# A change to a kernel

A Trainium2 kernel in raw Bass. Each change is traced through the code before it is run; then its result is given, and at the end why.

## The inputs

The reference program's inputs, by name, type and shape:

~~~text
x: float32 [8, 64, 512]
ctx_2048: float32 [8, 1601, 512]
L0_xattn_ln_w: float32 [512]
L0_xattn_ln_b: float32 [512]
L0_xattn_wq: float32 [2048, 512]
L0_xattn_wq_scale: float32 []
L0_xattn_q_in_scale: float32 [512]
L0_xattn_wqx: float32 [2048, 512]
L0_xattn_wqx_scale: float32 []
L0_xattn_qx_in_scale: float32 [512]
L0_xattn_wk: float32 [1024, 512]
L0_xattn_wk_scale: float32 []
L0_xattn_k_in_scale: float32 [512]
L0_xattn_wv: float32 [1024, 512]
L0_xattn_wv_scale: float32 []
L0_xattn_v_in_scale: float32 [512]
L0_xattn_w_kv_x: float32 [2048, 512]
L0_xattn_qln_w: float32 [128]
L0_xattn_qln_b: float32 [128]
L0_xattn_kln_w: float32 [128]
L0_xattn_kln_b: float32 [128]
L0_xattn_qxln_w: float32 [128]
L0_xattn_qxln_b: float32 [128]
L0_xattn_kxln_w: float32 [128]
L0_xattn_kxln_b: float32 [128]
L0_xattn_wproj: float32 [512, 4096]
L0_xattn_proj_w_scale: float32 []
L0_xattn_proj_in_scale: float32 []
L0_xattn_proj_smooth: float32 [4096]
L0_attn_gamma: float32 [512]
L0_attn_beta: float32 [512]
L0_attn_W1: float32 [128, 512]
L0_attn_b1: float32 [128]
L0_attn_W2: float32 [64, 128]
L0_attn_b2: float32 [64]
L0_attn_W3: float32 [1, 64]
L0_attn_b3: float32 [1]
L0_attn_Wqkv: float32 [192, 512]
L0_attn_bqkv: float32 [192]
L0_attn_Wout: float32 [512, 64]
L0_attn_bout: float32 [512]
L0_ffn_w1: float32 [2048, 512]
L0_ffn_b1: float32 [2048]
L0_ffn_w2: float32 [512, 2048]
L0_ffn_b2: float32 [512]
~~~

## The kernel

This version passes the check below. Parts that the changes do not touch are left out, as marked.

~~~python
from contextlib import ExitStack
import concourse.bass as bass
from concourse import mybir
P = 128
F32 = mybir.dt.float32
F32R = mybir.dt.float32r
BF16 = mybir.dt.bfloat16
FP8 = mybir.dt.float8e4
ALU = mybir.AluOpType
ACT = mybir.ActivationFunctionType
AX = mybir.AxisListType
EPS = 1e-5
SCALE = float(P) ** -0.5
ds = bass.ds
def cross_attention(nc, sems, ctx_t, ctx_n, q_dram, row_dram, wk_dram, wv_dram, rstd_dram, out_dram, ident_dram):
    B, SK, E = ctx_n.shape
    KP = ctx_t.shape[3]
    G = q_dram.shape[1]
    C = E // P
    NT = -(-SK // P)
    LAST = SK - (NT - 1) * P
    NG = -(-NT // 4)
    THIRD = KP // 3
    CH = [(0, 402), (402, 400), (802, 400), (1202, 400)]
    T0 = 3 * C
    PIECES = T0 + NT
    RING = 5
    assert KP % 6 == 0 and KP == CH[-1][0] + CH[-1][1] and PIECES % RING == 0 and G % 2 == 0
    NSTEP = B * G
    PE, DVE, ACT_, POOL, SP = nc.tensor, nc.vector, nc.scalar, nc.gpsimd, nc.sync
    with ExitStack() as stack:
        def sb(name, shape, dt=F32):
            return stack.enter_context(nc.sbuf_tensor(name, shape, dt))
        def ps(name, shape):
            return stack.enter_context(nc.psum_tensor(name, shape, F32))
        def sem(name):
            return sems.enter_context(nc.semaphore(name))
# ... lines 38 to 108 left out
        def wait(eng, s, value):
            if not (isinstance(value, int) and value <= 0):
                eng.wait_ge(s, value)
                if not isinstance(value, int) and eng in (SP, POOL):
                    eng.sem_inc(s_carry[eng], 1)
        def hi_engine(k):
            return ACT_
        def lo_engine(k):
            return DVE
        def upto(engine_of, eng, k):
            return sum(engine_of(i) is eng for i in range(k + 1))
        def wait_split(eng, b, k):
            for who, s in s_lo.items():
                wait(eng, s, b * upto(lo_engine, who, PIECES - 1) + upto(lo_engine, who, k))
        def load_piece(b, k):
            bb, kk = (b, k - RING) if k >= RING else (b - 1, k - RING + PIECES)
            who = lo_engine(kk)
            wait(SP, s_lo[who], bb * upto(lo_engine, who, PIECES - 1) + upto(lo_engine, who, kk))
            if k < T0:
                third, c = divmod(k, C)
                src, dst = ctx_t[b, c, :, third * THIRD:(third + 1) * THIRD], stage[:, k % RING, :]
            else:
                t = k - T0
                rows = P if t < NT - 1 else LAST
                src, dst = ctx_n[b, t * P:t * P + rows, :], stage[0:rows, k % RING, 0:E]
            SP.dma_start(dst, src).then_inc(s_stage[k % RING], 16)
        def load_wk(n, g):
            wait(SP, s_wk, n)
            SP.dma_start(wk_raw[:], wk_dram[:, g, :, :]).then_inc(s_wkin, 16)
        def load_wv(n, g):
            wait(SP, s_wv, n)
            SP.dma_start(wv_raw[:], wv_dram[:, :, g * P:(g + 1) * P]).then_inc(s_wvin, 16)
        def load_q(n, b, g):
            wait(SP, s_q, n - 1)
            wait(SP, s_bias, n - 1)
            SP.dma_start(q_raw[:, g % 2, 0:P], q_dram[b, g, :, :]).then_inc(s_qin[g % 2], 16)
            SP.dma_start(q_raw[:, g % 2, P:P + 1], row_dram[b, g, :].rearrange("(r a) -> r a", a=1)).then_inc(s_qin[g % 2], 16)
# ... lines 146 to 167 left out
        def split_wk(n, g):
            wait(POOL, s_wkin, 16 * (n + 1))
            wait(POOL, s_kx, 4 * (n - 1))
            POOL.tensor_scalar(wk_hi[:, g % 2, :, :], wk_raw[:], 1.0, None, ALU.mult).then_inc(s_wkh, 1)
            wait(POOL, s_wkh, n + 1)
            POOL.tensor_tensor(wk_lo[:, g % 2, :, :], wk_raw[:], wk_hi[:, g % 2, :, :].bitcast(F32),
                               ALU.subtract).then_inc(s_wk, 1)
        def split_wv(n):
            wait(POOL, s_wvin, 16 * (n + 1))
            wait(POOL, s_o, n)
            POOL.tensor_copy(wv_hi[:], wv_raw[:]).then_inc(s_wvh, 1)
            wait(POOL, s_wvh, n + 1)
            POOL.tensor_tensor(wv_lo[:], wv_raw[:], wv_hi[:].bitcast(F32), ALU.subtract).then_inc(s_wv, 1)
        def split_q(n, b, g):
            nth = b * (G // 2) + g // 2 + 1
            wait(POOL, s_qin[g % 2], 32 * nth)
            wait(POOL, s_sc, 4 * n)
            q = q_raw[:, g % 2, 0:P]
            POOL.tensor_copy(q_hi[:], q).then_inc(s_qh, 1)
            wait(POOL, s_qh, n + 1)
            POOL.tensor_tensor(q_lo[:], q, q_hi[:].bitcast(F32), ALU.subtract).then_inc(s_q, 1)
# ... lines 189 to 218 left out
        def c_par(j):
            return j % 2
# ... lines 221 to 233 left out
        def key_rstd(n, b, g):
            wait(ACT_, s_ssqe, 4 * (n + 1))
            wait(ACT_, s_var, n)
            ACT_.dma_start(ssq_col[:], ssq_row[0:1, :]).then_inc(s_col, 16)
            wait(POOL, s_col, 16 * (n + 1))
            wait(POOL, s_pow, n)
            POOL.tensor_scalar(var_col[:], ssq_col[:], EPS, None, ALU.add).then_inc(s_var, 1)
            wait(POOL, s_var, n + 1)
            wait(POOL, s_rst, 16 * n)
            POOL.tensor_tensor(rstd_col[:], var_col[:], minus_half[:], ALU.pow).then_inc(s_pow, 1)
            wait(POOL, s_pow, n + 1)
            POOL.dma_start(rstd_dram[b, g, :].rearrange("(p t) -> p t", p=P), rstd_col[:]).then_inc(s_rst, 16)
        def spread_rstd(n, b, g):
            wait(SP, s_rst, 16 * (n + 1))
            wait(SP, s_ttr, 4 * n)
            SP.dma_start(rstd_bc[:], rstd_dram[b, g, 0:KP].partition_broadcast(P)).then_inc(s_bc, 16)
        def scores(n, g, j):
# ... lines 251 to 266 left out
            DVE.tensor_tensor_reduce(prob[:, c0:c0 + v], sc_ps[:, c_par(j), 0:v], rstd_bc[:, c0:c0 + v],
                                     1.0, -3.0e38, ALU.mult, ALU.max, chunk_max[:, j:j + 1]).then_inc(s_ttr, 1)
        def softmax_bias(n, g):
            row_term = q_raw[:, g % 2, P:P + 1]
            wait(DVE, s_ttr, 4 * (n + 1))
            wait(DVE, s_q, n + 1)
            DVE.tensor_reduce(row_max[:], chunk_max[:], AX.X, ALU.max).then_inc(s_max, 1)
            wait(DVE, s_max, n + 1)
            DVE.tensor_scalar(neg_bias[:], row_max[:], row_term, -SCALE, ALU.add, ALU.mult).then_inc(s_neg, 1)
            wait(DVE, s_neg, n + 1)
            wait(DVE, s_exp, n)
            DVE.scalar_tensor_tensor(exp_bias[:], row_term, SCALE, neg_bias[:], ALU.mult,
                                     ALU.add).then_inc(s_bias, 1)
        def exponentials(n):
            wait(ACT_, s_bias, n + 1)
            wait(ACT_, s_inv, n)
            ACT_.activation(prob[:, 0:SK], prob[:, 0:SK], ACT.Exp, bias=exp_bias[:, 0:1], scale=SCALE,
                            accum_out=row_sum[:]).then_inc(s_exp, 1)
        def tiles(t):
            return range(4 * t, min(4 * t + 4, NT))
# ... lines 287 to 320 left out
        def value_norm(n):
            wait(DVE, s_exp, n + 1)
            wait(DVE, s_ue, n)
            DVE.reciprocal(inv_sum[:], row_sum[:]).then_inc(s_inv, 1)
            wait(ACT_, s_inv, n + 1)
            wait(ACT_, s_u, NG * (n + 1))
            wait(ACT_, s_utr, n)
            ACT_.activation(u_sb[:], u_ps[:], ACT.Copy, scale=inv_sum[:, 0:1]).then_inc(s_ue, 1)
        def value_t(n):
            wait(PE, s_ue, n + 1)
            wait(PE, s_ptl, NG * n + 3)
            for i in range(C):
                mm = PE.transpose(t_ps[:, 0, i * P:(i + 1) * P], u_sb[:, i * P:(i + 1) * P], ident[:])
            mm.then_inc(s_utr, 1)
            src = t_ps[:, 0, :].rearrange("p (i r) -> p i r", i=C)
            wait(ACT_, s_utr, n + 1)
            wait(ACT_, s_o, n)
            ACT_.activation(ut_hi[:], src, ACT.Copy).then_inc(s_uth, 1)
            wait(DVE, s_uth, n + 1)
            DVE.tensor_tensor(ut_lo[:], src, ut_hi[:].bitcast(F32), ALU.subtract).then_inc(s_utl, 1)
        def output(n, b, g):
# ... lines 342 to 353 left out
            S = P // 2
# ... lines 355 to 375 left out
            def refill(place):
                for _ in range(min(at.get(place, 0), len(left))):
                    kk = left.pop(0)
                    split_piece(whose, kk)
                    if kk + RING < PIECES:
                        load_piece(whose, kk + RING)
# ... lines 382 to 474 left out
class Line:
    def __init__(self, nc, stack, n_dma=32):
        self.of = {e: stack.enter_context(nc.semaphore(f"line_{n}")) for n, e in
                   (("pe", nc.tensor), ("dve", nc.vector), ("act", nc.scalar), ("pool", nc.gpsimd))}
        self.count = {e: 0 for e in self.of}
        self.dma_sems = [stack.enter_context(nc.semaphore(f"line_dma{i}")) for i in range(n_dma)]
        self.dma_count = [0] * n_dma
        self.n_dma = 0
        self.met = {}
    def did(self, eng, ins):
        self.count[eng] += 1
        ins.then_inc(self.of[eng], 1)
        return self.of[eng], self.count[eng]
    def need(self, eng, *marks):
        for mark in marks:
            if mark is None:
                continue
            s, v = mark
            if self.met.get((eng, s), 0) < v:
                eng.wait_ge(s, v)
                self.met[eng, s] = v
    def dma(self, queue, out, in_, *marks):
        i = self.n_dma % len(self.dma_sems)
        self.n_dma += 1
        s = self.dma_sems[i]
        self.need(queue, *marks)
        if self.dma_count[i]:
            self.need(queue, (s, 16 * self.dma_count[i]))
        self.dma_count[i] += 1
        queue.dma_start(out, in_).then_inc(s, 16)
        return s, 16 * self.dma_count[i]
    def drain(self, *queues):
        for q in queues:
            for s, n in zip(self.dma_sems, self.dma_count):
                if n:
                    self.need(q, (s, 16 * n))
COLS = {}
N_COLS = 0
# ... lines 513 to 518 left out
ROWS = {}
N_ROWS = 0
for _name, _n in (("bout", 512), ("ffn_b2", 512), ("bv", 64), ("wq_scale", 1), ("wqx_scale", 1),
                  ("wk_scale", 1), ("wv_scale", 1), ("proj_w_scale", 1), ("proj_in_scale", 1), ("b3", 1)):
    ROWS[_name] = (N_ROWS, N_ROWS + _n)
    N_ROWS += _n
class Tokens:
    def __init__(self, nc, line, stack, dram, tag):
        self.nc, self.line, self.dram = nc, line, dram
        sb = lambda name, shape, dt=F32: stack.enter_context(nc.sbuf_tensor(f"{name}_{tag}", shape, dt))
        self.cols = sb("cols", [P, N_COLS])
        self.rows = sb("rows", [P, N_ROWS])
        self.ident = sb("ident", [P, P])
        self.const = [line.dma(nc.sync, self.cols[:], dram["cols"]),
                      line.dma(nc.sync, self.rows[:], dram["rows"][0, :].partition_broadcast(P)),
                      line.dma(nc.sync, self.ident[:], dram["ident"])]
        self.minus_half = sb("minus_half_t", [P, 4])
        line.need(nc.gpsimd, line.did(nc.gpsimd, nc.gpsimd.memset(self.minus_half[:], -0.5)))
    def col(self, name, i=0):
        a = COLS[name][0] + i
        return self.cols[:, a:a + 1]
    def row(self, name):
        a, b = ROWS[name]
        return self.rows[:, a:b]
    def layernorm(self, pool, src, dst, mark):
        nc, line = self.nc, self.line
        stats, mv, ve, rstd = pool
        V, G = nc.vector, nc.gpsimd
# ... lines 547 to 551 left out
        line.need(G, m)
        m = line.did(G, G.tensor_scalar(ve[:], mv[:, :, 1], EPS, None, ALU.add))
        line.need(G, m)
        m = line.did(G, G.tensor_tensor(rstd[:], ve[:], self.minus_half[:], ALU.pow))
        line.need(V, m)
        for t in range(4):
            m = line.did(V, V.tensor_scalar(dst[:, t, :], src[:, t, :], mv[:, t, 0:1], rstd[:, t:t + 1],
                                            ALU.subtract, ALU.mult))
        return m
    def norm_pool(self, stack, tag):
        sb = lambda name, shape: stack.enter_context(self.nc.sbuf_tensor(f"{name}_{tag}", shape, F32))
        return sb("stats", [P, 4, 6]), sb("mv", [P, 4, 2]), sb("ve", [P, 4]), sb("rstd", [P, 4])
    def to_features(self, src, dst, banks, mark, scale=None, shift=None):
        nc, line = self.nc, self.line
# ... lines 566 to 582 left out
    def quantize_steps(self, tmp, src, recip, dst, dst_free, *marks):
        nc, line = self.nc, self.line
        V, A = nc.vector, nc.scalar
        t1, t2, c2, a8, h8, g8, d = tmp
        line.need(V, *marks)
        for c in range(4):
            m = line.did(V, V.tensor_scalar(t1[:, c, :], src[:, c, :], recip[:, c:c + 1], 448.0, ALU.mult, ALU.min))
        line.need(V, m)
        m2 = line.did(V, V.tensor_scalar(t2[:], t1[:], -448.0, None, ALU.max))
# ... lines 592 to 603 left out
        line.need(V, m, dst_free)
        yield line.did(V, V.scalar_tensor_tensor(dst[:], d[:], 2.0, a8[:], ALU.mult, ALU.add))
    def quant_tmp(self, stack, tag):
        sb = lambda name, dt: stack.enter_context(self.nc.sbuf_tensor(f"{name}_{tag}", [P, 4, 512], dt))
        return (sb("t1", F32), sb("t2", BF16), sb("c2", BF16), sb("a8", FP8), sb("h8", FP8), sb("g8", FP8),
                sb("d", BF16))
def project_tokens(nc, line, tk):
    dram = tk.dram
    PE, V, A, G, SP = nc.tensor, nc.vector, nc.scalar, nc.gpsimd, nc.sync
    need, did, dma = line.need, line.did, line.dma
    with ExitStack() as stack:
        sb = lambda name, shape, dt=F32: stack.enter_context(nc.sbuf_tensor(name, shape, dt))
        ps = lambda name, shape: stack.enter_context(nc.psum_tensor(name, shape, F32))
# ... lines 617 to 626 left out
        with ExitStack() as inner:
            x_sb = inner.enter_context(nc.sbuf_tensor("x_a", [P, 4, 512], F32))
            x1 = inner.enter_context(nc.sbuf_tensor("x1_a", [P, 4, 512], F32))
# ... lines 630 to 637 left out
            for i, s in enumerate(("wq_scale", "wqx_scale", "wk_scale", "wv_scale")):
                m_sc = did(V, V.tensor_scalar(w_sc[:, 4 * i:4 * i + 4], tk.cols[:, a + 4 * i:a + 4 * i + 4],
                                              tk.row(s), None, ALU.mult))
            need(V, m_sc, m_ln)
            need(A, m_sc)
# ... lines 643 to 662 left out
        def load_block(n):
            w, _, _, _, i = blocks[n]
            landed[n] = dma(SP, w_raw[:, n % 2, :, :],
                            dram[w].rearrange("(c p) o -> p c o", p=P)[:, :, 512 * i:512 * i + 512], used_raw[n % 2])
# ... lines 667 to 675 left out
        def quantize(n):
            w, sc, head, kind, blk = blocks[n]
            if sc in quant_of:
                return
            slot = len(quant_of) % 2
            quant_of[sc] = None
            for m in tk.quantize_steps(tmp, lnT, recip[:, 4 * sc:4 * sc + 4], xq[:, slot, :, :], xq_free[slot]):
                quant_of[sc] = (slot, m)
                yield m
        def weights_high(n, c):
            r, sc = n % 2, blocks[n][1]
            e = G if c == 3 else A
            scale = w_sc[:, 4 * sc + c:4 * sc + c + 1]
            need(e, landed[n], used_w[r])
            if e is G:
                ins = G.tensor_scalar(w_hi[:, r, c, :], w_raw[:, r, c, :], scale, None, ALU.mult)
            else:
                ins = A.activation(w_hi[:, r, c, :], w_raw[:, r, c, :], ACT.Copy, scale=scale)
            split[n, c] = did(e, ins)
        def weights_low(n, c):
            r, sc = n % 2, blocks[n][1]
            need(V, landed[n], used_w[r], split[n, c])
            split[n] = used_raw[r] = did(V, V.scalar_tensor_tensor(
                w_lo[:, r, c, :], w_raw[:, r, c, :], w_sc[:, 4 * sc + c:4 * sc + c + 1],
                w_hi[:, r, c, :].bitcast(F32), ALU.mult, ALU.subtract))
            if c == 3 and n + 2 < len(blocks):
                load_block(n + 2)
        def product(i):
# ... lines 704 to 727 left out
            need(G, m)
            need(G, did(G, G.tensor_scalar(ve[:, u, :], mv[:, u, :, 1], EPS, None, ALU.add)))
            at[i] = did(G, G.tensor_tensor(rstd[:, u, :], ve[:, u, :], tk.minus_half[:], ALU.pow))
        def normalise(i):
# ... lines 732 to 736 left out
            m = did(V, V.scalar_tensor_tensor(shift[:, u, :], mv[:, u, :, 0], -1.0, rstd[:, u, :],
                                              ALU.mult, ALU.mult))
            need(A, m, qn_free[u])
            for h in range(4):
# ... lines 741 to 743 left out
        def turn(i):
# ... lines 745 to 768 left out
            if eng is V:
                ins = V.tensor_scalar(dst, src, tk.col(kind + "ln_w"), tk.col(kind + "ln_b"), ALU.mult, ALU.add)
            else:
                ins = A.activation(dst, src, ACT.Identity, scale=tk.col(kind + "ln_w"), bias=tk.col(kind + "ln_b"))
# ... lines 773 to 781 left out
        def store_row_terms(blk):
# ... lines 783 to 795 left out
            prev_qx[-1] = m
            rows_stored[:] = [dma(SP, dram["row_cross"][:, 2 * blk:2 * blk + 2, :].rearrange("b g r -> g b r").unsqueeze(0),
                                  row_sb[:].rearrange("o g (b r) -> o g b r", b=8), *row_free)]
        items = 4 * len(blocks)
# ... lines 800 to 805 left out
        flat = raw.rearrange("p (k d) -> p k d", d=P)
        need(V, did(V, V.tensor_reduce(mean[:], flat, AX.X, ALU.add)))
        m = did(V, V.tensor_scalar(neg[:], mean[:], 1.0 / P, None, ALU.mult))
        need(G, m)
        m = did(G, G.tensor_tensor(flat, flat, neg[:].unsqueeze(2).broadcast_to([P, 32, P]), ALU.subtract))
        centred = [dma(SP, dram["wk_c"][:, :, c, :], raw[:, 1024 * c:1024 * c + 1024].rearrange("p (g d) -> p g d", d=P), m)
                   for c in range(4)]
# ... lines 813 to 830 left out
        m_t = (at[A], at[V])
        m_v = at["v"]
        need(V, at["rows"], *qn_free)
        prob, probT = w_raw[:, 0, 0:2, :], w_raw[:, 0, 2:4, :]
# ... lines 835 to 839 left out
        o_sb = sb("o_s", [P, 2, 512])
        need(PE, *m_t, m_v)
        p_free, pt_free, o_free, p_ready, s_ready = [None] * 2, [None] * 2, [None] * 2, {}, {}
        units = [(t, gh) for t in range(4) for gh in range(2)]
        def scores(i):
            t, gh = units[i]
            u, bank = i % 2, mm_ps[:, i % 2, :]
            need(PE, mm_free[u])
            for gi in range(4):
                g = 4 * gh + gi
                for b2 in range(2):
                    tok = slice(t * P + b2 * 64, t * P + b2 * 64 + 64)
                    ins = PE.matmul(bank[:, (2 * gi + b2) * 64:(2 * gi + b2 + 1) * 64], qT[:, g, 2 * t + b2, :],
                                    kT[:, g, tok], start=True, stop=True)
            s_ready[i] = did(PE, ins)
        def less_maximum(i):
            u = i % 2
            s3 = mm_ps[:, u, :].rearrange("p (k j) -> p k j", j=64)
            need(V, s_ready[i], p_free[u])
            need(V, did(V, V.tensor_reduce(mx[:, u, :], s3, AX.X, ALU.max)))
            mm_free[u] = did(V, V.tensor_tensor(prob[:, u, :].rearrange("p (k j) -> p k j", j=64), s3,
                                                mx[:, u, :].unsqueeze(2).broadcast_to([P, 8, 64]), ALU.subtract))
        def exponentials(i):
            u = i % 2
            need(A, mm_free[u])
            p_ready[i] = did(A, A.activation(prob[:, u, :], prob[:, u, :], ACT.Exp, scale=SCALE))
        def normalise_sum(i):
            u = i % 2
            p3 = prob[:, u, :].rearrange("p (k j) -> p k j", j=64)
            need(V, p_ready[i])
            need(V, did(V, V.tensor_reduce(sm[:, u, :], p3, AX.X, ALU.add)))
            need(V, did(V, V.reciprocal(inv[:, u, :], sm[:, u, :])))
            p_ready[i] = did(V, V.tensor_tensor(p3, p3, inv[:, u, :].unsqueeze(2).broadcast_to([P, 8, 64]), ALU.mult))
        def mix(i):
            t, gh = units[i]
            u = i % 2
            need(PE, p_ready[i], tr_free[u])
            for gi in range(4):
                ins = PE.transpose(tr_ps[:, u, gi * P:(gi + 1) * P], prob[:, u, gi * P:(gi + 1) * P], tk.ident[:])
            m = p_free[u] = did(PE, ins)
            need(A, m, pt_free[u])
            m = tr_free[u] = did(A, A.activation(probT[:, u, :], tr_ps[:, u, :], ACT.Copy))
            if i < 7:
                exponentials(i + 1)
            need(PE, m, mm_free[2], mm_free[3])
            for gi in range(4):
                g = 4 * gh + gi
                for b2 in range(2):
                    half_rows = slice(64 * b2, 64 * b2 + 64)
                    ins = PE.matmul(mm_ps[:, 2 + b2, gi * P:(gi + 1) * P],
                                    v_sb[half_rows, t, g * P:(g + 1) * P],
                                    probT[half_rows, u, gi * P:(gi + 1) * P], start=True, stop=True)
            m = pt_free[u] = did(PE, ins)
            for b2, e in enumerate((V, A)):
                need(e, m, o_free[b2])
                if e is V:
                    ins = V.tensor_copy(o_sb[:, b2, :], mm_ps[:, 2 + b2, :])
                else:
                    ins = A.activation(o_sb[:, b2, :], mm_ps[:, 2 + b2, :], ACT.Copy)
                m_o = mm_free[2 + b2] = did(e, ins)
                tok = slice(t * P + b2 * 64, t * P + b2 * 64 + 64)
                o_free[b2] = dma(SP, dram["cat"][8 * gh:8 * gh + 8, :, tok].rearrange("f d s -> d f s"),
                                 o_sb[:, b2, :].rearrange("d (f s) -> d f s", s=64), m_o)
        scores(0)
        less_maximum(0)
        exponentials(0)
        for i in range(8):
            if i < 7:
                scores(i + 1)
            normalise_sum(i)
            if i < 7:
                less_maximum(i + 1)
            mix(i)
        line.drain(SP)
def project_out(nc, line, tk, x2, w1_raw):
    dram = tk.dram
    PE, V, A, G, SP = nc.tensor, nc.vector, nc.scalar, nc.gpsimd, nc.sync
    need, did, dma = line.need, line.did, line.dma
    with ExitStack() as stack:
        sb = lambda name, shape, dt=F32: stack.enter_context(nc.sbuf_tensor(name, shape, dt))
        acc = stack.enter_context(nc.psum_tensor("acc_ps", [P, 4, 512], F32))
        x_sb = sb("x_c", [P, 4, 512])
        recip = sb("recip_c", [P, 32])
        psc = sb("psc", [P, 1])
        raw = sb("cat_raw", [P, 2, 4, 512])
        w_raw = sb("wp_raw", [P, 2, 4, 512])
        catq = sb("catq", [P, 2, 4, 512], F32R)
        w_hi = sb("wp_hi", [P, 2, 4, 512], F32R)
        w_lo = sb("wp_lo", [P, 2, 4, 512], F32R)
        tmp = [tk.quant_tmp(stack, "c0"), tk.quant_tmp(stack, "c1")]
        m_x = dma(SP, x_sb[:], dram["x"].rearrange("(t p) e -> p t e", p=P))
        a = COLS["smooth"][0]
        m_r = did(V, V.reciprocal(recip[:], tk.cols[:, a:a + 32]))
        m_p = did(V, V.tensor_tensor(psc[:], tk.row("proj_in_scale"), tk.row("proj_w_scale"), ALU.mult))
        free, raw_in, w_in, steps = [None] * 2, {}, {}, {}
        def load_heads(n, *marks):
            raw_in[n] = dma(SP, raw[:, n % 2, :, :],
                            dram["cat"][4 * n:4 * n + 4, :, :].rearrange("f d s -> d f s"), *marks)
        def load_weights(n, *marks):
            w_in[n] = dma(SP, w_raw[:, n % 2, :, :],
                          dram["wprojT"][512 * n:512 * n + 512, :].rearrange("(f d) o -> d f o", d=P), *marks)
        def start(n):
            r = n % 2
            steps[n] = tk.quantize_steps(tmp[r], raw[:, r, :, :], recip[:, 4 * n:4 * n + 4], catq[:, r, :, :],
                                         free[r], raw_in[n], m_r)
            m = next(steps[n])
            if n + 2 < 8:
                load_heads(n + 2, m)
        for n in range(2):
            load_heads(n)
            load_weights(n)
        start(0)
        for n in range(8):
            r = n % 2
            need(A, w_in[n], free[r])
            m = did(A, A.activation(w_hi[:, r, :, :], w_raw[:, r, :, :], ACT.Copy))
            need(G, m, w_in[n], free[r])
            m_w = did(G, G.tensor_tensor(w_lo[:, r, :, :], w_raw[:, r, :, :], w_hi[:, r, :, :].bitcast(F32), ALU.subtract))
            if n + 1 < 8:
                start(n + 1)
            *_, m_q = steps[n]
            if n + 2 < 8:
                load_weights(n + 2, m_w)
            if n == 2:
                landed = load_ternary(line, SP, dram["ffn_w1T"], w1_raw)
            need(PE, m_q, m_w)
            for t in range(4):
                for f in range(4):
                    for part in (w_hi, w_lo):
                        ins = PE.matmul(acc[:, t, :], catq[:, r, f, t * P:(t + 1) * P], part[:, r, f, :],
                                        start=(n == 0 and f == 0 and part is w_hi),
                                        stop=(n == 7 and f == 3 and part is w_lo))
            free[r] = did(PE, ins)
        need(V, free[1], m_x, m_p)
        for t in range(4):
            m = did(V, V.scalar_tensor_tensor(x2[:, t, :], acc[:, t, :], psc[:, 0:1], x_sb[:, t, :], ALU.mult, ALU.add))
        line.drain(SP)
        return m, landed
def sparse_attention(nc, line, tk, x2, x3, w1_place, landed, mark):
    dram = tk.dram
    PE, V, A, G, SP = nc.tensor, nc.vector, nc.scalar, nc.gpsimd, nc.sync
    need, did, dma = line.need, line.did, line.dma
    BIG = 3.0e38
    TOPK = 6
    with ExitStack() as stack:
        sb = lambda name, shape, dt=F32: stack.enter_context(nc.sbuf_tensor(name, shape, dt))
        ps = lambda name, shape: stack.enter_context(nc.psum_tensor(name, shape, F32))
        s_ps = ps("s_ps_d", [P, 4, 512])
        b_ps = ps("b_ps_d", [P, 2, 512])
        sim_ps = ps("sim_ps_d", [P, 512])
        v_ps = ps("v_ps_d", [P, 512])
        xln = sb("xln_d", [P, 4, 512])
        y = sb("y_d", [P, 4, 512])
        yT = sb("yT_d", [P, 4, 512])
        w1 = sb("w1_d", [P, 4, P])
        wq2 = sb("wq2_d", [P, 4, 2, 64])
        wk2 = sb("wk2_d", [P, 4, 2, 64])
        wv = sb("wv_d", [P, 4, 64])
        w2 = sb("w2_d", [P, 64])
        wout = sb("wout_d", [64, 512])
        w3b = sb("w3b_d", [P, 2])
        blockmask = sb("blockmask", [P, 32])
        halfmask = sb("halfmask", [P, 4])
        offdiag = sb("offdiag", [P, 64])
        hT = sb("hT", [P, 512])
        hTb = sb("hTb", [P, 512])
        qbd = sb("qbd", [P, 4, 2, 64])
        k2 = sb("k2", [P, 4, 64])
        v2 = sb("v2", [P, 8, 64])
        vblk = sb("vblk", [P, 8, 64])
        pool = tk.norm_pool(stack, "d")
        qkv = dram["wqkvT"].rearrange("(c p) o -> p c o", p=P)
        loads = [dma(SP, w1[:], dram["w1aT"].rearrange("(c p) o -> p c o", p=P)),
                 *(dma(SP, wq2[:, :, h, :], qkv[:, :, 0:64]) for h in range(2)),
                 *(dma(SP, wk2[:, :, h, :], qkv[:, :, 64:128]) for h in range(2)),
                 dma(SP, wv[:], qkv[:, :, 128:192]), dma(SP, w2[:], dram["w2aT"]), dma(SP, wout[:], dram["woutT"]),
                 dma(SP, blockmask[:], dram["blockmask"]), dma(SP, halfmask[:], dram["halfmask"]),
                 dma(SP, offdiag[:], dram["offdiag"])]
        sums, thr, ones = sb("sums_d", [P, 5]), sb("thr_d", [P, 2]), sb("ones_d", [P, P])
        need(PE, did(G, G.memset(ones[:], 1.0)))
        m_sums = abs_sums(nc, line, w1_place[0], landed, yT[:].rearrange("p c s -> p (c s)"), sums)
        m = tk.layernorm(pool, x2, xln, mark)
        need(G, m)
        m = tk.layernorm(pool, xln, y, m)
        m = tk.to_features(y, yT, [b_ps[:, 0, :], b_ps[:, 1, :]], m, "gamma", "beta")
        for e in (PE, V, G):
            need(e, m, *loads)
        m_thr = ternary_threshold(nc, line, sums, ones, sim_ps[:, 0:1], thr, m_sums)
        for c in range(4):
            ins = PE.matmul(s_ps[:, 0, :], w1[:, c, :], yT[:, c, :], start=(c == 0), stop=(c == 3))
        m_h = did(PE, ins)
        for c in range(4):
            ins = PE.matmul(s_ps[:, 1, :], wq2[:, c, :, :].rearrange("p h e -> p (h e)"), yT[:, c, :],
                            start=(c == 0), stop=(c == 3))
        m_q = did(PE, ins)
        for c in range(4):
            ins = PE.matmul(s_ps[:, 2, :], wk2[:, c, :, :].rearrange("p h e -> p (h e)"), yT[:, c, :],
                            start=(c == 0), stop=(c == 3))
        m_k = did(PE, ins)
        vx_in = sb("y2_d", [P, 4, 8, 2, 64])
        for h in range(2):
            m_y2 = did(V, V.tensor_copy(vx_in[:, :, :, h, :], yT[:].rearrange("p c (b s) -> p c b s", b=8)))
        need(PE, m_y2)
        for b in range(8):
            for c in range(4):
                ins = PE.matmul(v_ps[:, b * 64:(b + 1) * 64], vx_in[:, c, b, :, :].rearrange("p h s -> p (h s)"),
                                wv[:, c, :], start=(c == 0), stop=(c == 3))
        m_v = did(PE, ins)
        need(A, m_h)
        did(A, A.activation(hT[:], s_ps[:, 0, :], ACT.Copy))
        m_h = did(A, A.activation(hTb[:], s_ps[:, 0, :], ACT.Identity, bias=tk.col("b1")))
        m_z = did(G, G.memset(qbd[:], 0.0))
        m_w3 = did(G, G.memset(w3b[:], 0.0))
        need(A, m_z, m_q, m_k, m_w3)
        for b2 in range(2):
            hr = slice(64 * b2, 64 * b2 + 64)
            did(A, A.activation(qbd[hr, :, b2, :], s_ps[hr, 1, :].rearrange("p (k h s) -> p k h s", h=2, s=64)[:, :, b2, :],
                                ACT.Identity, bias=tk.col("bq")[hr, :]))
            did(A, A.activation(k2[hr, :, :], s_ps[hr, 2, :].rearrange("p (k h s) -> p k h s", h=2, s=64)[:, :, b2, :],
                                ACT.Identity, bias=tk.col("bk")[hr, :]))
            m_qk = did(A, A.activation(w3b[hr, b2:b2 + 1], tk.col("w3")[hr, :], ACT.Copy))
        need(V, m_v)
        need(V, did(V, V.tensor_tensor(v2[:], v_ps[:].rearrange("p (b e) -> p b e", b=8),
                                       tk.row("bv").unsqueeze(1).broadcast_to([P, 8, 64]), ALU.add)))
        m_vb = did(V, V.tensor_tensor(vblk[:].rearrange("p b (k x) -> p (b k) x", x=4),
                                      v2[:].rearrange("p b (k x) -> p (b k) x", x=4),
                                      halfmask[:].unsqueeze(1).broadcast_to([P, P, 4]), ALU.mult))
        sim2 = sb("sim2", [P, 4, 72])
        kblk = sb("kblk", [P, 2, 32, 64])
        kb_free, kb_ready = [None] * 2, {}
        need(G, m_qk)
        def spread_keys(k):
            need(G, kb_free[k % 2])
            kb_ready[k] = did(G, G.tensor_tensor(
                kblk[:, k % 2, :, :], k2[:, k, :].unsqueeze(1).broadcast_to([P, 32, 64]),
                blockmask[:].unsqueeze(2).broadcast_to([P, 32, 64]), ALU.mult))
        m_i = did(G, G.memset(sim2[:], -BIG))
        moved = []
        with ExitStack() as inner:
            isb = lambda name, shape: inner.enter_context(nc.sbuf_tensor(name, shape, F32))
            pair1 = isb("pair1", [P, 4, 64, 64])
            pair2 = isb("pair2", [P, 4, 512])
            simx = y[0:2, :, :].rearrange("p (r c) s -> p r (c s)", r=2)
            below = yT[:].rearrange("p c s -> p (c s)")
            m_w1 = m_y2
            p1_free, p2_free, b_free, row_free = [None] * 4, [None] * 4, [None] * 2, [None] * 2
            p1_ready, p2_ready, sx_free = {}, {}, [(), ()]
            need(V, m_h)
            need(G, m_h)
            need(PE, m_qk, m_vb)
            def last_layer(m):
                k, ch = divmod(m, 8)
                bank = (sim_ps, v_ps)[m % 2]
                need(PE, p2_ready[m], row_free[m % 2])
                mark = p2_free[m % 4] = did(PE, PE.matmul(bank[0:2, :], w3b[:], pair2[:, m % 4, :], start=True, stop=True))
                r, h = m // 2 % 2, m % 2
                need(A, mark, *(sx_free[r] if h == 0 else ()))
                mark = row_free[m % 2] = did(A, A.activation(simx[:, r, 512 * h:512 * h + 512], bank[0:2, :],
                                                             ACT.Identity, bias=tk.row("b3")[0:2, :]))
                if h == 1:
                    i0 = 8 * (ch - 1)
                    sx_free[r] = [dma(SP, sim2[64 * b2 + i0:64 * b2 + i0 + 16, k, 0:64],
                                      simx[b2:b2 + 1, r, :].rearrange("o (i j) -> o i j", j=64), mark, m_i)
                                  for b2 in range(2)]
                    moved.extend(sx_free[r])
            def first_layer(k, q):
                i0 = 16 * q
                for b2, eng in enumerate((V, G)):
                    b, r = 2 * k + b2, (2 * k + b2) % 4
                    need(eng, p1_free[r])
                    hb, hh = hTb[:, b * 64 + i0:b * 64 + i0 + 16], hT[:, b * 64:(b + 1) * 64]
                    part = pair1[:, r, i0:i0 + 16, :]
                    m = did(eng, eng.tensor_tensor(part, hb.unsqueeze(2).broadcast_to([P, 16, 64]),
                                                   hh.unsqueeze(1).broadcast_to([P, 16, 64]), ALU.subtract))
                    need(A, m)
                    p1_ready[k, q] = did(A, A.activation(part, part, ACT.Relu))
            for q in range(4):
                first_layer(0, q)
            for k in range(4):
                for ch in range(8):
                    item = 8 * k + ch
                    need(PE, b_free[ch % 2], p1_ready[k, ch // 2])
                    for b2 in range(2):
                        r = (2 * k + b2) % 4
                        ins = PE.matmul(b_ps[64 * b2:64 * b2 + 64, ch % 2, :], w2[:],
                                        pair1[:, r, 8 * ch:8 * ch + 8, :].rearrange("p i j -> p (i j)"),
                                        start=True, stop=True)
                    m = did(PE, ins)
                    need(V, m, p2_free[item % 4])
                    p2_ready[item] = b_free[ch % 2] = did(V, V.tensor_scalar(
                        pair2[:, item % 4, :], b_ps[:, ch % 2, :], tk.col("b2"), 0.0, ALU.add, ALU.max))
                    if item >= 1:
                        last_layer(item - 1)
                    if ch < 4 and k < 3:
                        first_layer(k + 1, ch)
                    if ch == 5:
                        m_w1 = ternary_quarter(nc, line, w1_place, k, below[:], thr, m_thr, m_w1)
                p1_free[(2 * k) % 4] = p1_free[(2 * k + 1) % 4] = m
            last_layer(31)
            spread_keys(0)
            spread_keys(1)
            for e in (V, A, G):
                need(e, *moved)
        picked = sb("picked", [P, 4, 72])
        mask = sb("mask", [P, 4, 64])
        top = sb("top", [P, 4, 8])
        need(V, did(V, V.tensor_tensor(sim2[:, :, 0:64], sim2[:, :, 0:64],
                                       offdiag[:].unsqueeze(1).broadcast_to([P, 4, 64]), ALU.mult)))
        for k in range(4):
            m = did(V, V.max(top[:, k, :], sim2[:, k, 0:64]))
        need(V, m)
        need(V, did(V, V.memset(top[:, :, TOPK:8], -BIG)))
        for k in range(4):
            m = did(V, V.match_replace(picked[:, k, :], top[:, k, :], sim2[:, k, :], BIG))
        need(V, m)
        m_mask = did(V, V.tensor_scalar(mask[:], picked[:, :, 0:64], BIG, -1.0e30, ALU.not_equal, ALU.mult))
        need(V, m_mask)
        sc = sb("sc_d", [P, 32, 64])
        prob = sb("prob_d", [P, 2, 32, 64])
        probT = sb("probT_d", [P, 4, 512])
        mx = sb("mx_d", [P, 32])
        sm = sb("sm_d", [P, 32])
        inv = sb("inv_d", [P, 32])
        ao = sb("ao_d", [P, 4, 64])
        aoT = sb("aoT_d", [64, 512])
        need(V, m_qk)
        pr_free, pr_ready = [None] * 2, [None] * 2
        ao_free, s_free, sc_free, pt_free, b_free = None, None, None, None, [None] * 2
        def weigh(k):
            nonlocal s_free, sc_free
            r = k % 2
            need(PE, kb_ready[k], s_free)
            for i in range(4):
                ins = PE.matmul(s_ps[:, i, :], qbd[:, k, :, :].rearrange("p b s -> p (b s)"),
                                kblk[:, r, 8 * i:8 * i + 8, :].rearrange("p h s -> p (h s)"), start=True, stop=True)
            m = kb_free[r] = did(PE, ins)
            if k < 2:
                spread_keys(k + 2)
            need(V, m, sc_free)
            s3 = s_ps[:].rearrange("p i (h j) -> p (i h) j", j=64)
            m = s_free = did(V, V.scalar_tensor_tensor(sc[:], s3, 2.0 ** -0.5,
                                                       mask[:, k, :].unsqueeze(1).broadcast_to([P, 32, 64]),
                                                       ALU.mult, ALU.add))
            need(V, m)
            need(V, did(V, V.tensor_reduce(mx[:], sc[:], AX.X, ALU.max)))
            need(V, pr_free[r])
            m = did(V, V.tensor_tensor(prob[:, r, :, :], sc[:], mx[:].unsqueeze(2).broadcast_to([P, 32, 64]),
                                       ALU.subtract))
            sc_free = m
        def exponentials(k):
            r = k % 2
            need(A, sc_free)
            pr_ready[r] = did(A, A.activation(prob[:, r, :, :], prob[:, r, :, :], ACT.Exp))
        def mix(k):
            nonlocal ao_free, pt_free
            r = k % 2
            need(V, pr_ready[r], ao_free)
            m_s = did(V, V.tensor_reduce(sm[:], prob[:, r, :, :], AX.X, ALU.add))
            need(V, m_s)
            need(V, did(V, V.reciprocal(inv[:], sm[:])))
            need(PE, pr_ready[r])
            for i in range(4):
                need(PE, b_free[i % 2])
                for hp in range(4):
                    ins = PE.transpose(b_ps[:, i % 2, hp * P:(hp + 1) * P],
                                       prob[:, r, 8 * i + 2 * hp:8 * i + 2 * hp + 2, :].rearrange("p h j -> p (h j)"),
                                       tk.ident[:])
                m = did(PE, ins)
                need(A, m, pt_free)
                b_free[i % 2] = m_p = did(A, A.activation(probT[:, i, :], b_ps[:, i % 2, :], ACT.Copy))
            pr_free[r] = m
            need(V, m)
            need(PE, m_p, ao_free)
            for hp in range(16):
                ins = PE.matmul(v_ps[:, hp * 8:hp * 8 + 8],
                                probT[:, hp // 4, (hp % 4) * P:(hp % 4 + 1) * P],
                                vblk[:, 2 * k:2 * k + 2, 4 * hp:4 * hp + 4], start=True, stop=True)
            m = pt_free = did(PE, ins)
            need(V, m)
            for b2 in range(2):
                hr = slice(64 * b2, 64 * b2 + 64)
                src = v_ps[hr, 0:P].rearrange("p (q b x) -> p q b x", q=16, b=2)[:, :, b2, :]
                ao_free = did(V, V.tensor_tensor(
                    ao[hr, k, :].rearrange("p (q h d) -> p q h d", h=2, d=2), src.rearrange("p q (h d) -> p q h d", d=2),
                    inv[hr, :].rearrange("p (q h) -> p q h", h=2).unsqueeze(3).broadcast_to([64, 16, 2, 2]), ALU.mult))
        weigh(0)
        exponentials(0)
        for k in range(4):
            if k < 3:
                weigh(k + 1)
            mix(k)
            if k < 3:
                exponentials(k + 1)
        m = ao_free
        need(PE, m)
        for k in range(4):
            ins = PE.transpose(sim_ps[0:64, k * P:(k + 1) * P], ao[:, k, :], tk.ident[:])
        m = did(PE, ins)
        need(A, m)
        m = did(A, A.activation(aoT[:], sim_ps[0:64, :], ACT.Copy))
        need(PE, m)
        for t in range(4):
            ins = PE.matmul(s_ps[:, t, :], aoT[:, t * P:(t + 1) * P], wout[:], start=True, stop=True)
        m = did(PE, ins)
        m1 = did(G, G.tensor_tensor(xln[:], xln[:], x2[:], ALU.add))
        need(G, m1)
        m1 = did(G, G.tensor_tensor(xln[:], xln[:], tk.row("bout").unsqueeze(1).broadcast_to([P, 4, 512]), ALU.add))
        need(V, m, m1)
        m = did(V, V.tensor_tensor(x3[:], s_ps[:], xln[:], ALU.add))
        line.drain(SP)
        return m, m_w1
def ternary_place(nc, stack, name, shape):
    with nc.sbuf_tensor(f"{name}_raw", shape, F32) as raw:
        pass
    w = stack.enter_context(nc.sbuf_tensor(name, shape, F32R))
    return raw, w
def load_ternary(line, queue, dram_w, raw, *marks):
    src = dram_w.rearrange("(c p) o -> p c o", p=P)
    n = src.shape[1] // 4
    return [line.dma(queue, raw[:, i * n:i * n + n, :], src[:, i * n:i * n + n, :], *marks)
            for i in range(4)]
def abs_sums(nc, line, raw, landed, junk, sums):
    A = nc.scalar
    flat = raw[:].rearrange("p c o -> p (c o)")
    for i in range(4):
        line.need(A, landed[i])
        m = line.did(A, A.activation(junk[:], flat[:, 2048 * i:2048 * i + 2048], ACT.Abs, accum_out=sums[:, i:i + 1]))
        line.need(A, m)
    return m
def ternary_threshold(nc, line, sums, ones, bank, thr, *marks):
    PE, V = nc.tensor, nc.vector
    need, did = line.need, line.did
    need(V, *marks)
    m = did(V, V.tensor_reduce(sums[:, 4:5], sums[:, 0:4], AX.X, ALU.add))
    need(PE, m)
    m = did(PE, PE.matmul(bank, ones[:], sums[:, 4:5], start=True, stop=True))
    need(V, m)
    need(V, did(V, V.tensor_scalar(thr[:, 0:1], bank, 1.0 / (512 * 2048), 0.7, ALU.mult, ALU.mult)))
    return did(V, V.tensor_scalar(thr[:, 1:2], thr[:, 0:1], -1.0, None, ALU.mult))
def ternary_quarter(nc, line, place, i, below, thr, *marks, on=None):
    V, G = nc.vector, on or nc.gpsimd
    raw, part = (x[:].rearrange("p c o -> p (c o)")[:, 2048 * i:2048 * i + 2048] for x in place)
    line.need(G, *marks)
    line.need(V, *marks)
    m = line.did(G, G.tensor_scalar(below[:], raw, thr[:, 1:2], None, ALU.is_le))
    line.need(V, m)
    return line.did(V, V.scalar_tensor_tensor(part, raw, thr[:, 0:1], below[:], ALU.is_ge, ALU.subtract))
def ternary_ffn(nc, line, tk, x3, w1t, m_w1, mark):
    dram = tk.dram
    PE, V, A, G, SP = nc.tensor, nc.vector, nc.scalar, nc.gpsimd, nc.sync
    need, did, dma = line.need, line.did, line.dma
    RING = 3
    with ExitStack() as stack:
        sb = lambda name, shape, dt=F32: stack.enter_context(nc.sbuf_tensor(name, shape, dt))
        ps = lambda name, shape: stack.enter_context(nc.psum_tensor(name, shape, F32))
        h_ps = ps("h_ps_e", [P, RING, 512])
        o_ps = ps("o_ps_e", [P, 4, 512])
        m_ps = ps("m_ps_e", [P, 512])
        place = ternary_place(nc, stack, "w2t", [P, 16, 512])
        w2t = place[1]
        below = sb("below_e", [P, 2, 2048])
        junk = sb("junk_e", [P, 2048])
        ones = sb("ones_e", [P, P])
        sums = sb("sums_e", [P, 5])
        thr = sb("thr_e", [P, 2])
        xn = sb("xn_e", [P, 4, 512])
        xT = sb("xT_e", [P, 4, 512])
        x_hi = sb("xhi_e", [P, 4, 512], F32R)
        x_lo = sb("xlo_e", [P, 4, 512], F32R)
        h = sb("h_e", [P, RING, 512])
        h_hi = sb("hhi_e", [P, RING, 512], F32R)
        h_lo = sb("hlo_e", [P, RING, 512], F32R)
        pool = tk.norm_pool(stack, "e")
        landed = load_ternary(line, SP, dram["ffn_w2T"], place[0])
        m_1 = did(G, G.memset(ones[:], 1.0))
        m = tk.layernorm(pool, x3, xn, mark)
        m = tk.to_features(xn, xT, [h_ps[:, 0, :], h_ps[:, 1, :]], m)
        need(V, m)
        need(PE, m)
        m = did(V, V.tensor_copy(x_hi[:], xT[:]))
        need(V, m)
        m_x = did(V, V.tensor_tensor(x_lo[:], xT[:], x_hi[:].bitcast(F32), ALU.subtract))
        m_sums = abs_sums(nc, line, place[0], landed, junk, sums)
        need(PE, m_1)
        m_thr = ternary_threshold(nc, line, sums, ones, m_ps[:, 0:1], thr, m_sums)
        need(PE, m_w1, m_x)
        hs_ready, hs_free, hp_free, w_ready, w_below = {}, [None] * RING, [None] * RING, {}, {}
        def hidden(f):
            r = f % RING
            need(PE, hs_free[r])
            for c in range(4):
                for part in (x_hi, x_lo):
                    ins = PE.matmul(h_ps[:, r, :], w1t[:, c, f * P:(f + 1) * P], part[:, c, :],
                                    start=(c == 0 and part is x_hi), stop=(c == 3 and part is x_lo))
            m = did(PE, ins)
            need(A, m, hs_free[r])
            m = did(A, A.activation(h[:, r, :], h_ps[:, r, :], ACT.Gelu, bias=tk.col("ffn_b1", f)))
# ... lines 1337 to 1341 left out
        def output(f):
            r = f % RING
            need(PE, hs_ready[f], w_ready[f // 4])
            for t in range(4):
                for part in (h_hi, h_lo):
                    ins = PE.matmul(o_ps[:, t, :], part[:, r, t * P:(t + 1) * P], w2t[:, f, :],
                                    start=(f == 0 and part is h_hi), stop=(f == 15 and part is h_lo))
            hp_free[r] = did(PE, ins)
        w_ready[0] = ternary_quarter(nc, line, place, 0, below[:, 0, :], thr, m_thr, on=V)
        hidden(0)
        hidden(1)
        for f in range(16):
            if f % 4 == 0 and f < 12:
                q = f // 4 + 1
                w_ready[q] = ternary_quarter(nc, line, place, q, below[:, q % 2, :], thr, m_thr, w_ready.get(q - 2))
            if f + 2 < 16:
                hidden(f + 2)
            output(f)
        need(G, m_x)
        m1 = did(G, G.tensor_tensor(xn[:], x3[:], tk.row("ffn_b2").unsqueeze(1).broadcast_to([P, 4, 512]), ALU.add))
        need(V, hp_free[15 % RING], m1)
        for t in range(4):
            m = did(V, V.tensor_tensor(xT[:, t, :], o_ps[:, t, :], xn[:, t, :], ALU.add))
            dma(SP, dram["out"][t * P:(t + 1) * P, :], xT[:, t, :], m)
        line.drain(SP)
def build(nc, dram):
    with ExitStack() as stack:
        line = Line(nc, stack)
# ... lines 1370 to 1376 left out
        with ExitStack() as keep:
# ... lines 1378 to 1380 left out
            x2 = keep.enter_context(nc.sbuf_tensor("x2", [P, 4, 512], F32))
            x3 = keep.enter_context(nc.sbuf_tensor("x3", [P, 4, 512], F32))
            w1_place = ternary_place(nc, keep, "w1t", [P, 4, 2048])
            m, landed = project_out(nc, line, tk, x2, w1_place[0])
            nc.all_engine_barrier()
            m, m_w1 = sparse_attention(nc, line, tk, x2, x3, w1_place, landed, m)
            nc.all_engine_barrier()
            ternary_ffn(nc, line, tk, x3, w1_place[1], m_w1, m)
def kernel(**inputs):
    import numpy as np
# ... lines 1391 to 1393 left out
    X, T = "L0_xattn_", "L0_attn_"
    def column(v):
        return v.reshape(-1, P).T
# ... lines 1397 to 1406 left out
    row_parts = {
        "bout": a[T + "bout"], "ffn_b2": a["L0_ffn_b2"], "bv": a[T + "bqkv"][128:192], "b3": a[T + "b3"],
        **{n: a[X + n] for n in ("wq_scale", "wqx_scale", "wk_scale", "wv_scale", "proj_w_scale", "proj_in_scale")},
    }
    ctx = a["ctx_2048"]
    B, SK, E = ctx.shape
    KP = 1602
# ... lines 1414 to 1416 left out
    arrays = {
# ... lines 1418 to 1423 left out
        "blockmask": ((lane[:, None] % 64) // 2 == np.arange(32)[None, :]).astype(np.float32),
        "halfmask": (lane[:, None] // 64 == np.arange(4)[None, :] // 2).astype(np.float32),
        "offdiag": (lane[:, None] % 64 != np.arange(64)[None, :]).astype(np.float32),
        "wqT": a[X + "wq"].T, "wqxT": a[X + "wqx"].T, "wkT": a[X + "wk"].T, "wvT": a[X + "wv"].T,
# ... lines 1428 to 1434 left out
    for name, v in arrays.items():
        v = ins[f"in_{name}"] = np.ascontiguousarray(v)
        dram[name] = nc.dram_tensor(f"in_{name}", v.shape, F32, kind="ExternalInput").ap()
    for name, shape in (("q_cross", (B, 8, P, P)), ("row_cross", (B, 8, P)), ("wk_c", (P, 8, 4, P)),
                        ("rstd", (B, 8, 13 * P)), ("cat", (32, P, 512))):
        dram[name] = nc.dram_tensor(f"scratch_{name}", shape, F32, kind="Internal").ap()
    dram["out"] = nc.dram_tensor("out_dram", (B * 64, E), F32, kind="ExternalOutput").ap()
# ... lines 1442 to 1445 left out
~~~

## The check

Each version is built for the chip and then run in the instruction-level simulator with its race detector on. The run must end, and the outputs must be finite and agree with the reference within bounds. A version can fail by a data race, a semaphore race, a deadlock, NaN or inf, wrong values, a read of memory that it has not written, or a refusal by the build. The simulator fills memory that was never written with NaN and refuses most reads of bytes that still belong to an earlier tile. The race detector takes semaphore waits and drains, with what follows from them, as order. Queue order serves between TensorE's matmuls and transposes, except in the row-tile case below; on another engine it does not order a compute instruction's write after an earlier compute instruction's read, whatever the distance. It also counts as data races, when nothing orders them, two engines on one PSUM bank and 32-partition quadrant, reads included; two matmuls from different row tiles of one tiling mode into one bank and quadrant; and two Pool instructions in which different Q7 cores both read or both write the same 16 partitions, the cores being counted from each operand's start partition. A wait on an engine's compute instruction covers its earlier compute instructions. Most reads of SBUF or PSUM bytes last written under another tensor's name are refused, padding included.

## Change 1, to the kernel above

~~~diff
--- before.py
+++ after.py
@@ -1058,18 +1058,11 @@
             did(A, A.activation(k2[hr, :, :], s_ps[hr, 2, :].rearrange("p (k h s) -> p k h s", h=2, s=64)[:, :, b2, :],
                                 ACT.Identity, bias=tk.col("bk")[hr, :]))
             m_qk = did(A, A.activation(w3b[hr, b2:b2 + 1], tk.col("w3")[hr, :], ACT.Copy))
-        need(V, m_v)
-        need(V, did(V, V.tensor_tensor(v2[:], v_ps[:].rearrange("p (b e) -> p b e", b=8),
-                                       tk.row("bv").unsqueeze(1).broadcast_to([P, 8, 64]), ALU.add)))
-        m_vb = did(V, V.tensor_tensor(vblk[:].rearrange("p b (k x) -> p (b k) x", x=4),
-                                      v2[:].rearrange("p b (k x) -> p (b k) x", x=4),
-                                      halfmask[:].unsqueeze(1).broadcast_to([P, P, 4]), ALU.mult))
         sim2 = sb("sim2", [P, 4, 72])
         kblk = sb("kblk", [P, 2, 32, 64])
         kb_free, kb_ready = [None] * 2, {}
-        need(G, m_qk)
         def spread_keys(k):
-            need(G, kb_free[k % 2])
+            need(G, m_qk, kb_free[k % 2])
             kb_ready[k] = did(G, G.tensor_tensor(
                 kblk[:, k % 2, :, :], k2[:, k, :].unsqueeze(1).broadcast_to([P, 32, 64]),
                 blockmask[:].unsqueeze(2).broadcast_to([P, 32, 64]), ALU.mult))
@@ -1086,7 +1079,6 @@
             p1_ready, p2_ready, sx_free = {}, {}, [(), ()]
             need(V, m_h)
             need(G, m_h)
-            need(PE, m_qk, m_vb)
             def last_layer(m):
                 k, ch = divmod(m, 8)
                 bank = (sim_ps, v_ps)[m % 2]
@@ -1115,6 +1107,13 @@
                     p1_ready[k, q] = did(A, A.activation(part, part, ACT.Relu))
             for q in range(4):
                 first_layer(0, q)
+            need(V, m_v)
+            need(V, did(V, V.tensor_tensor(v2[:], v_ps[:].rearrange("p (b e) -> p b e", b=8),
+                                           tk.row("bv").unsqueeze(1).broadcast_to([P, 8, 64]), ALU.add)))
+            m_vb = did(V, V.tensor_tensor(vblk[:].rearrange("p b (k x) -> p (b k) x", x=4),
+                                          v2[:].rearrange("p b (k x) -> p (b k) x", x=4),
+                                          halfmask[:].unsqueeze(1).broadcast_to([P, P, 4]), ALU.mult))
+            need(PE, m_qk, m_vb)
             for k in range(4):
                 for ch in range(8):
                     item = 8 * k + ch
@@ -1133,7 +1132,7 @@
                     if ch < 4 and k < 3:
                         first_layer(k + 1, ch)
                     if ch == 5:
-                        m_w1 = ternary_quarter(nc, line, w1_place, k, below[:], thr, m_thr, m_w1)
+                        m_w1 = ternary_quarter(nc, line, w1_place, k, below[:], thr, m_thr, m_w1, m_k)
                 p1_free[(2 * k) % 4] = p1_free[(2 * k + 1) % 4] = m
             last_layer(31)
             spread_keys(0)
~~~

### Trace

1. The diff, hunk by hunk.
   - Hunk 1a removes the `need(V, m_v)` / `v2` / `vblk` block from its place after the `w3b` copies. It touches `v_ps`, `v2`, `vblk`, `halfmask` and the mark `m_vb`.
   - Hunk 1b removes the stand-alone `need(G, m_qk)` and puts `m_qk` into the `need` inside `spread_keys`. It touches `kblk` and `k2`.
   - Hunk 2 removes `need(PE, m_qk, m_vb)` from before the helper functions.
   - Hunk 3 puts the removed V block and the PE wait after the four `first_layer(0, q)` calls and before the `for k` loop.
   - Hunk 4 adds `m_k` to the marks of `ternary_quarter`, which touches `below`, a view of `yT`.

2. Hunk 1a: do names and allocations hold? `v2`, `vblk`, `v_ps` and `halfmask` are allocated at the top of the function and outlive `inner`. `sim2` and `kblk` keep their allocation order, and `pair1` and `pair2` still follow, so no address moves. `m_vb` is now assigned inside the `with` body, which opens no new scope, before its only reader, `need(PE, m_qk, m_vb)`.

3. Does the moved block still wait for its inputs? `need(V, m_v)` moves with it, and `m_v` marks the last of the 32 matmuls into `v_ps`. `halfmask` is covered by `need(e, m, *loads)` for V earlier. The `v2` write is awaited by its own `need(V, did(...))` before `vblk` reads it. Both outputs have the same shapes as before, [P, 8, 64]. The first op has one PSUM input and one SBUF input, within the limit of one PSUM tensor input for VectorE.

4. Could `v_ps` be overwritten before V reads it in the later place? The next PE writer of that bank is `last_layer` with odd m, `bank[0:2, :]`. The first such call is m = 1, issued when item = 2. PE passes `need(PE, m_qk, m_vb)` before item 0, and `m_vb` is a V mark after the `v_ps` read. No PE instruction lies between the old and the new place of that wait, since `first_layer` uses only V, G and A. The bank has no second engine on it in that window. `sim_ps` is similar: `ternary_threshold` has V read `bank`, and `m_vb` is a later V mark, so the PE write at m = 0 follows it.

5. Does V now run `first_layer(0, q)` without an order it used to get from `m_v`? Each call for b2 = 0 reads `hTb[:, i0:i0+16]` and `hT[:, 0:64]` and writes `pair1[:, 0, i0:i0+16, :]`. `need(V, m_h)` stands before it, and the rebound `m_h` is the A mark of `hTb`, after the `hT` activation, so it covers both. `p1_free[0]` is None, and `pair1` has had no other user since the barrier before this function. The four q values write i0 = 0, 16, 32 and 48, which are disjoint. A then waits on `m` before each Relu in place.

6. Can the new order deadlock? V's queue is `vx_in` copies, then four subtractions after `m_h`, then `m_v`, `v2`, `vblk`.
   - PE reaches `m_v` after `need(PE, m_y2)`, and `m_y2` is earlier on V.
   - `m_h` needs only A after the first PE group.
   - A's Relus stand behind `need(A, m_z, m_q, m_k, m_w3)`. Those are PE marks and G memsets, and the memsets are ahead of G's first `first_layer` op.
   - PE then waits for `m_qk` on A and `m_vb` on V, neither of which needs a later PE instruction.
   The graph has no cycle.

7. Hunk 1b: what did the dropped G wait cover? `m_qk` on A meant that `k2` was written and, through A's waits, that PE had reached `m_k`. The G instructions now free of it are `memset(sim2)`, the G half of `first_layer`, and the `ternary_quarter` comparisons. Each is checked below.
   - `memset(sim2)`: does it meet anything pending? `sim2` is new in this phase; its DMA writers wait on `m_i`, and `need(V, ...)` on `moved` follows. Its neighbour on Pool is now the `w3b` memset directly. Both write different tensors starting at partition 0, so core k serves the same partitions in both.
   - `first_layer` with b2 = 1: G writes `pair1[:, 1, ...]` in the first trips and reads `hTb` and `hT` after `need(G, m_h)`. For k + 1 = 1, r = 3 is unused; for k + 1 = 2, r = 1 waits on `p1_free[1]`, the mark of k = 0's last `b_ps` matmuls; k + 1 = 3 uses r = 3 with k = 1's mark.

8. Does G overwrite `yT` too early through `below`? G's comparison writes all 2048 columns of `yT`. The readers are the PE matmuls of `w1`, `wq2` and `wk2` (marks m_h, m_q, m_k in that order) and two V copies into `vx_in`. The v matmuls read `vx_in`, not `yT`. With `m_qk` gone, the PE reads would be uncovered for G. Hunk 4 passes `m_k` at ch = 5, and `line.need(G, *marks)` waits on it. `m_k` is the mark on the last PE group that reads `yT`, and a wait on a compute instruction covers the engine's earlier compute instructions, so all twelve reads are ordered. `m_w1 = m_y2` covers both V copies at k = 0. The writers before, `abs_sums`'s junk and `to_features`, precede the `m` that G awaited; part of `to_features` is left out, but its mark is used as before.

9. Is the extra argument legal? `ternary_quarter(..., thr, *marks, on=None)` takes `m_k` as a third mark; `m_k` is a (semaphore, value) pair never rebound in the function. For k = 1 to 3, `m_w1` is the V mark from the previous quarter, which orders G's rewrite of `below` after V's read. V is also given `m_k`, but `need` emits no wait for it, since V has already waited on later PE marks such as `m_v`, so nothing blocks.

10. `spread_keys`: is `k2` ordered when G reads it? `need(G, m_qk, kb_free[k % 2])` waits on the last `w3b` copy on A, after both `k2` activations. The calls are k = 0 and 1 after the loop, then 2 and 3 from `weigh`, with `kb_free` set by PE. At k = 0 `kb_free` is None and `need` skips it. `blockmask` is in `loads`, awaited by G. `m_qk` is not rebound, so the closure reads the right mark.

11. Does any later G instruction lean on the dropped early wait? `need(e, *moved)` for G follows the loop, `spread_keys` has passed `m_qk` by then, and the final `xln` additions read `xln` and `x2`, ordered by the earlier `m`. Nothing remains uncovered. PE reads of `qbd`, `w3b` and `vblk` keep the `need(PE, m_qk, m_vb)` ahead of the loop.

12. Semaphores: every `Line` engine count rises by one per `did`, and `need` recomputes its values at trace time, so moving calls renumbers consistently and adds no second incrementer.

13. Weighing: no fault found. The riskiest new access is G's write of `below` over `yT` without its old wait, closed by `m_k` in `line.need(G, *marks)`. Next is the later V read of `v_ps`, closed by the relocated `need(PE, m_qk, m_vb)`. The forecast is that the version passes.

Verdict before the run: it passes the check (chance of passing: 95 in 100).

### Result

The version passed the check.

## Why change 1 passed

A near version failed with a data race:

~~~text
RaceCondition: Single-core race (core 0)
WRITE(yT_d) without proper synchronization with prior op READ(yT_d) which is PE instruction #9722, but this WRITE is only synchronized with PE instructions through #9717.
Prior Instruction I-12799 :  PE Matmult out=[dt.float32@s_ps_d_set+1024:[[2048, 128], [1, 512]]] in=[dt.float32@yT_d_set:[[2048, 128], [1, 512]], dt.float32@wk2_d_set:[[512, 128], [1, 128]]] start_tensor_calc=True stop_tensor_calc=False tile_size=(128, 128) tile_position=(0, 0) 
[cut]
~~~

From that version to this one:

~~~diff
--- before.py
+++ after.py
@@ -1133,5 +1133,5 @@
                         first_layer(k + 1, ch)
                     if ch == 5:
-                        m_w1 = ternary_quarter(nc, line, w1_place, k, below[:], thr, m_thr, m_w1)
+                        m_w1 = ternary_quarter(nc, line, w1_place, k, below[:], thr, m_thr, m_w1, m_k)
                 p1_free[(2 * k) % 4] = p1_free[(2 * k + 1) % 4] = m
             last_layer(31)
~~~

The riskiest point is Pool's first write of `below`, which is `yT`, in `ternary_quarter` at k = 0, ch = 5. Twelve PE matmuls read `yT`, ending with the `wk2` group marked `m_k`. The old `need(G, m_qk)` covered them, because A waited on `m_k` before the copies that `m_qk` marks. With that wait moved into `spread_keys`, called only after the loop, Pool's remaining PE knowledge comes from `need(G, m_h)`, which reaches only the `w1` matmuls. `m_w1` is `m_y2`, a V copy mark, and `p1_free` is still None for the Pool calls made by then.

The added `m_k` restores the order: `line.need(G, *marks)` waits on the last PE reader, and by the check's rule a wait on an engine's compute instruction covers its earlier compute instructions.

The near version lacks only that argument. Its message names a write of `yT_d` against PE #9722, a matmul reading `wk2_d` with start true, so c = 0, with order only through #9717. Counting one id per matmul, #9717 is the last `w1` matmul, which fits `m_h`. The cut message does not name the writer; it is Pool's `is_le`, since no other instruction printed after those matmuls writes `yT`. Later quarters wait on a V mark that follows `m_v`.

The rule that an engine needs a wait before overwriting another's unread input comes from the skill pages (engines synchronise only through semaphores) and the message.

The trace in hindsight. One clause of step 8 is too broad: without `m_qk` and `m_k` only the eight `wq2` and `wk2` reads were uncovered for Pool, since `need(G, m_h)` still covered the four `w1` reads. The other steps hold. Step 8 decided it: it asked whether Pool overwrites `yT` through `below` too early, counted twelve PE reads, and closed them with `m_k`. The near version's race on `yT_d` against a `wk2` matmul confirms that the reads after the `w1` group were uncovered without that mark. Step 8 leans in part on the left-out lines of `to_features` and says so. The pass settles for the simulator the later `v_ps` read of step 4 and the deadlock question of step 6; a chip was not run.

To carry over. When a stand-alone wait on one engine is moved into a later helper, list every instruction it covered in between, including writes through an alias such as `below` over `yT`, and check that each still waits on the last reader.
